# CIN kernel: shorter head set and earlier quad-shared path, reordered chunk loop, start-up loads, warm-up matmuls and pooling schedule

A Trainium2 kernel in Tile, reviewed for correctness before it was run.

## The reference

~~~python
import numpy as np
import jax
import jax.numpy as jnp
def _softmax(x, axis=-1):
    return jax.nn.softmax(x, axis=axis)
def _gelu(x):
    return jax.nn.gelu(x, approximate=True)
def _silu(x):
    return jax.nn.silu(x)
def _sigmoid(x):
    return jax.nn.sigmoid(x)
def _layernorm(x, axis=-1, eps=1e-5):
    m = jnp.mean(x, axis=axis, keepdims=True)
    v = jnp.var(x, axis=axis, keepdims=True)
    return (x - m) / jnp.sqrt(v + eps)
def _scatter_add(tgt, idx, src, axis=0):
    return tgt.at[idx].add(src)
def _segment_sum(src, seg, n):
    return jax.ops.segment_sum(src, seg, n)
kernel_name = 'mk_rec_standalone_d1_rec_5a0562'
def setup_inputs(seed: int = 0):
    np.random.seed(seed)
    _w = jnp.asarray
    def _rec_inputs():
        import jax
        import jax.numpy as jnp
        _rk = jax.random.key(seed)
        r_x = -0.000520686 + 1.00062 * jax.random.normal(jax.random.fold_in(_rk, 1), (1024, 64, 16), jnp.float32)
        return r_x
    r_x = _rec_inputs()
    def _L0_rec_setup():
        import jax, jax.numpy as jnp
        import numpy as np
        B, F, E = (2048, 64, 16)
        CROSS = [128, 128, 128]
        def _cin_forward(x, Ws, bs, fc_w, fc_b, split_half=True):
            x0 = x
            h = x
            xs = []
            n = len(Ws)
            for i in range(n):
                z = jnp.einsum('bfe,bge->bfge', x0, h)
                Bn, f0, fh, e = z.shape
                z = z.reshape(Bn, f0 * fh, e)
                y = jnp.einsum('oc,bce->boe', Ws[i], z) + bs[i][None, :, None]
                if split_half and i != n - 1:
                    half = y.shape[1] // 2
                    x_i, h = (y[:, :half, :], y[:, half:, :])
                else:
                    x_i, h = (y, y)
                xs.append(x_i)
            pooled = jnp.sum(jnp.concatenate(xs, axis=1), axis=2)
            return pooled @ fc_w.T + fc_b
        key = jax.random.key(seed)
        ks = jax.random.split(key, 16)
        x = jax.random.normal(ks[0], (B, F, E), dtype=jnp.float32)
        prev = F
        ws, bs = ([], [])
        fc_in = 0
        for i, out_ch in enumerate(CROSS):
            in_ch = F * prev
            s = 1.0 / np.sqrt(in_ch)
            ws.append(jax.random.uniform(ks[1 + 2 * i], (out_ch, in_ch), jnp.float32, -s, s))
            bs.append(jax.random.uniform(ks[2 + 2 * i], (out_ch,), jnp.float32, -s, s))
            if i != len(CROSS) - 1:
                out_ch //= 2
            prev = out_ch
            fc_in += prev
        sfc = 1.0 / np.sqrt(fc_in)
        fc_w = jax.random.uniform(ks[10], (1, fc_in), jnp.float32, -sfc, sfc)
        fc_b = jax.random.uniform(ks[11], (1,), jnp.float32, -sfc, sfc)
        return {'x': x, 'W0': ws[0], 'b0': bs[0], 'W1': ws[1], 'b1': bs[1], 'W2': ws[2], 'b2': bs[2], 'fc_w': fc_w, 'fc_b': fc_b}
    _L0_rec_all = _L0_rec_setup()
    _L0_rec_in = {k: v for k, v in _L0_rec_all.items() if k in ('W0', 'b0', 'W1', 'b1', 'W2', 'b2', 'fc_w', 'fc_b', )}
    del _L0_rec_all
    return {
        "r_x": r_x,
        "L0_rec_W0": _L0_rec_in["W0"],
        "L0_rec_b0": _L0_rec_in["b0"],
        "L0_rec_W1": _L0_rec_in["W1"],
        "L0_rec_b1": _L0_rec_in["b1"],
        "L0_rec_W2": _L0_rec_in["W2"],
        "L0_rec_b2": _L0_rec_in["b2"],
        "L0_rec_fc_w": _L0_rec_in["fc_w"],
        "L0_rec_fc_b": _L0_rec_in["fc_b"],
    }
def reference(r_x, L0_rec_W0, L0_rec_b0, L0_rec_W1, L0_rec_b1, L0_rec_W2, L0_rec_b2, L0_rec_fc_w, L0_rec_fc_b):
    import jax
    import jax.numpy as jnp
    def _L0_rec_ref(x, W0, b0, W1, b1, W2, b2, fc_w, fc_b):
        import jax, jax.numpy as jnp
        import numpy as np
        B, F, E = (2048, 64, 16)
        CROSS = [128, 128, 128]
        def _cin_forward(x, Ws, bs, fc_w, fc_b, split_half=True):
            x0 = x
            h = x
            xs = []
            n = len(Ws)
            for i in range(n):
                z = jnp.einsum('bfe,bge->bfge', x0, h)
                Bn, f0, fh, e = z.shape
                z = z.reshape(Bn, f0 * fh, e)
                y = jnp.einsum('oc,bce->boe', Ws[i], z) + bs[i][None, :, None]
                if split_half and i != n - 1:
                    half = y.shape[1] // 2
                    x_i, h = (y[:, :half, :], y[:, half:, :])
                else:
                    x_i, h = (y, y)
                xs.append(x_i)
            pooled = jnp.sum(jnp.concatenate(xs, axis=1), axis=2)
            return pooled @ fc_w.T + fc_b
        return _cin_forward(x, [W0, W1, W2], [b0, b1, b2], fc_w, fc_b)
    y = _L0_rec_ref(r_x, L0_rec_W0, L0_rec_b0, L0_rec_W1, L0_rec_b1, L0_rec_W2, L0_rec_b2, L0_rec_fc_w, L0_rec_fc_b)
    return y
~~~

## The kernel before

This version passed the check below.

~~~python
from contextlib import ExitStack
import concourse.bass as bass
import concourse.tile as tile
from concourse import mybir
from concourse._compat import with_exitstack
F32 = mybir.dt.float32
AF = mybir.ActivationFunctionType
ALU = mybir.AluOpType
AX = mybir.AxisListType
F = 64
E = 16
B = 1024
CB = 32
N = CB * E
NCH = B // CB
NI = 4
NJ = 4
NT = NI * NJ
XR = 128 + NI
EXT = 96
HEAD = [4, 5, 6, 0, 1]
NF = len(HEAD)
KEPT = HEAD[-2:]
NV = 200
FIRST = 8
SQ = slice(96, 128)
@with_exitstack
def cin_kernel(ctx, tc, xra, xrb, xh, wh, w0r, w1h, w2t, wx1, wx0, vec, out):
    nc = tc.nc
    ctx.enter_context(tc.manual_schedule())
    const = ctx.enter_context(tc.tile_pool(name="const", bufs=1))
    setup = ctx.enter_context(tc.tile_pool(name="setup", bufs=1))
    xp = ctx.enter_context(tc.tile_pool(name="xp", bufs=3))
    zp = ctx.enter_context(tc.tile_pool(name="zp", bufs=12))
    sp = ctx.enter_context(tc.tile_pool(name="sp", bufs=2))
    ps = ctx.enter_context(tc.tile_pool(name="ps", bufs=2, space=bass.MemoryType.PSUM))
    dr = ctx.enter_context(tc.tile_pool(name="dr", bufs=1, space=bass.MemoryType.DRAM))
    halves = [slice(0, F), slice(F, 128)]
    def const_tile(name, shape):
        return const.tile(shape, F32, tag=name, name=name)
    def z_tile(name):
        return zp.tile([128, NI, N], F32, tag="z", name=name)
    def flat_tile(name):
        return z_tile(name).rearrange("p i n -> p (i n)")
    def set_tile(name):
        return setup.tile([128, NI * N], F32, tag="set", name=name)
    vs = const_tile("vs", [128, NV])
    nc.scalar.dma_start(out=vs, in_=vec)
    fc2, bh1, bh2 = vs[:, 0:1], vs[:, 1:2], vs[0:64, 2:3]
    bcol, fcol, fcb = vs[:, 3:5], vs[:, 5:7], vs[0:2, 7:8]
    w0ds, fcr = vs[:, 8:72], vs[:, 72:200]
    fv2 = const_tile("fv2", [128, 32])
    nc.scalar.copy(fv2, fc2.to_broadcast([128, 32]))
    pick = const_tile("pick", [128, 4])
    nc.gpsimd.memset(pick, 0.0)
    for k in range(4):
        nc.gpsimd.memset(pick[32 * k : 32 * k + 1, k : k + 1], 1.0)
    ones = const_tile("ones", [128, 2])
    nc.gpsimd.memset(ones, 0.0)
    nc.gpsimd.memset(ones[0:64, 0:1], 1.0)
    nc.gpsimd.memset(ones[64:128, 1:2], 1.0)
    w_all = const_tile("w_all", [128, NT + 1, 192])
    w_sq = const_tile("w_sq", [128, 192])
    v1w = const_tile("v1w", [128, F])
    bd = const_tile("bd", [128, 128])
    nc.gpsimd.memset(w_all[:, NT, :], 0.0)
    nc.gpsimd.memset(bd, 0.0)
    xas, xbs, zls, xxs = {}, {}, {}, {}
    def load_xa(c, at=slice(0, NI)):
        if c not in xas or at.start == 0:
            xas[c] = xp.tile([128, NI, N], F32, tag="xa", name=f"xa_{c}")
        nc.sync.dma_start(
            out=xas[c][:, at, :],
            in_=bass.AP(
                tensor=xra.tensor, offset=c * XR * N + at.start * N,
                ap=[[N, 128], [1, (at.stop - at.start) * N]],
            ),
        )
    def load_chunk(c):
        load_xa(c)
        xb = xp.tile([128, NJ, N], F32, tag="xb", name=f"xb_{c}")
        nc.sync.dma_start(out=xb, in_=xrb[c])
        xbs[c] = [xb[:, j, :] for j in range(NJ)]
    c0, c1, c2, c3, c4 = HEAD
    xb0 = z_tile("xb0")
    w0t = z_tile("w0t")
    w2s = [flat_tile(f"w2_{k}") for k in range(2)]
    w1s = set_tile("w1s")
    load_xa(c0, slice(0, 2))
    nc.sync.dma_start(out=xb0[:, 0, :], in_=xh)
    load_xa(c0, slice(2, 4))
    nc.sync.dma_start(out=w0t[:, 0, :], in_=wh)
    nc.sync.dma_start(out=xb0[:, 1:NJ, :], in_=xrb[c0][:, 1:NJ, :])
    nc.sync.dma_start(out=w0t[:, 1:NJ, :], in_=w0r)
    xbs[c0] = [xb0[:, j, :] for j in range(NJ)]
    w0s = [w0t[:, j, :].rearrange("p (i v g) -> p i v g", v=2, g=F) for j in range(NJ)]
    load_chunk(c1)
    for k in range(2):
        nc.sync.dma_start(out=w2s[k], in_=w2t[k])
    load_chunk(c2)
    nc.sync.dma_start(out=w1s, in_=w1h)
    acc = const_tile("acc", [128, 2, NCH // 2, CB])
    hb = const_tile("hb", [128, NF, N // 2])
    accs, uus, zs, ys = {}, {}, {}, {}
    def new_acc(c, n=N):
        accs[c] = ps.tile([128, n], F32, tag="acc", name=f"acc_{c}", bufs=4)
    def product(c, j, pieces=1):
        zs[c, j] = z_tile(f"z_{c}_{j}")
        n = NI // pieces
        for i in range(0, NI, n):
            nc.vector.tensor_tensor(
                zs[c, j][:, i : i + n, :], xas[c][:, i : i + n, :],
                xbs[c][j].unsqueeze(1).to_broadcast([128, n, N]), ALU.mult,
            )
        if j == NJ - 1:
            nc.scalar.activation(zs[c, j][SQ, 0, :], xas[c][SQ, 0, :], AF.Square)
    def squares(c):
        zls[c] = xp.tile([128, N], F32, tag="zl", name=f"zl_{c}", bufs=4)
        nc.scalar.activation(zls[c][0:64], xas[c][0:64, 0, :], AF.Square)
    def last_tile(c):
        if c < FIRST:
            squares(c)
            nc.scalar.copy(zls[c][64:128], xas[c][64:128, 0, :])
        else:
            if c % 4 == 0:
                zls[c // 4] = xp.tile([128, N], F32, tag="zl", name=f"sq_{c}", bufs=4)
            at = 32 * (c % 4)
            nc.scalar.activation(zls[c // 4][at : at + 32], xas[c][0:32, 0, :], AF.Square)
        if c % 2 == 0:
            xxs[c // 2] = sp.tile([128, N], F32, tag="xx", name=f"xx_{c}", bufs=4)
        to = halves[c % 2]
        nc.scalar.copy(xxs[c // 2][to], xas[c][to, 0, :])
    def w_cols(c):
        return slice(64, 192) if c >= FIRST and c % 2 else slice(0, 128)
    def contract(c, j):
        for i in range(NI):
            t = j * NI + i
            nc.tensor.matmul(
                accs[c], w_all[:, t, w_cols(c)], zs[c, j][:, i, :],
                start=(t == 0 and (c < FIRST or c % 4 < 2)),
                stop=(t == NT - 1 and c >= FIRST and c % 4 >= 2),
            )
    def contract_last(c):
        nc.tensor.matmul(accs[c], w_all[:, NT, 0:128], zls[c], start=False, stop=True)
    def contract_shared(first):
        for r in range(4):
            c, at = first + r, slice(32 * r, 32 * r + 32)
            nc.tensor.matmul(
                accs[c], w_sq[at, w_cols(c)], zls[first // 4][at], start=(r >= 2), stop=(r < 2),
                tile_position=(32 * r, 0),
            )
        for k in (first // 2, first // 2 + 1):
            ys[k] = ps.tile([128, N], F32, tag="y", name=f"y_{k}")
            for n in range(2):
                c, rows, q = 2 * k + n, halves[n], halves[1 - n]
                nc.tensor.matmul(
                    accs[c][q], v1w[rows], xxs[k][rows], start=False, stop=(c % 4 < 2),
                    skip_group_check=True,
                )
            for rows in halves:
                nc.tensor.matmul(ys[k][rows], bd[rows, rows], xxs[k][rows], start=True, stop=True)
    H2 = N // 2
    def half_contract(c, part, j):
        cols = slice(part * F, (part + 1) * F)
        rows = slice(0, F) if part == 0 and j == NJ else slice(0, 128)
        for t in (NT,) if j == NJ else range(j * NI, (j + 1) * NI):
            z = zls[c] if t == NT else zs[c, j][:, t % NI, :]
            for n in range(2):
                nc.tensor.matmul(
                    accs[c][halves[n]], w_all[rows, t, cols], z[rows, n * H2 : (n + 1) * H2],
                    start=(t == 0), stop=(t == NT),
                )
    def keep_h1(c):
        nc.scalar.activation(hb[:, HEAD.index(c), :], accs[c], AF.Identity, bias=bh1)
    def uu_tile(k):
        if k not in uus:
            uus[k] = sp.tile([128, 2, N], F32, tag="uu", name=f"uu_{k}")
        return uus[k]
    def factors(c):
        uu = uu_tile(c // 2)[halves[c % 2], 0, :]
        if c in HEAD:
            for n in range(2):
                at = halves[n]
                nc.vector.tensor_tensor(
                    uu[:, n * H2 : (n + 1) * H2], accs[c][at], hb[at, HEAD.index(c), :], ALU.mult
                )
            return
        h = halves[c % 2 if c >= FIRST else 0]
        q = sp.tile([128, N], F32, tag="q", name=f"q_{c}")
        nc.scalar.copy(q[h], accs[c][64 - h.start : 128 - h.start])
        nc.vector.scalar_tensor_tensor(uu, accs[c][h], bh1[h], q[h], ALU.add, ALU.mult)
    def v0x(k):
        ys[k] = ps.tile([128, N], F32, tag="y", name=f"y_{k}")
        nc.tensor.matmul(ys[k], bd, xxs[k], start=True, stop=True)
    def x_v0x(k):
        nc.vector.scalar_tensor_tensor(uu_tile(k)[:, 1, :], ys[k], cx, xxs[k], ALU.add, ALU.mult)
    def sums(k, rows=slice(0, 128), parts=slice(0, 2)):
        nc.vector.tensor_reduce(
            acc[rows, parts, k, :],
            uus[k][rows, parts].rearrange("p k (b e) -> p k b e", e=E),
            AX.X,
            ALU.add,
        )
    def h1_weights(j):
        nc.vector.tensor_tensor(
            w_all[:, j * NI : (j + 1) * NI, 0:64], w0s[j][:, :, 0, :], w0s[j][:, :, 1, :], ALU.add
        )
    new_acc(c0, H2)
    squares(c0)
    for j in range(NJ):
        product(c0, j, 2 if j == 0 else 1)
        if j == NJ - 1:
            nc.vector.memset(w0s[j][SQ, 0, 1, :], 0.0)
        h1_weights(j)
    nc.vector.tensor_copy(w_all[0:32, NT, 0:64], w0ds[0:32])
    for j in range(NJ + 1):
        half_contract(c0, 0, j)
    keep_h1(c0)
    squares(c1)
    load_chunk(c3)
    v2r = flat_tile("v2r")[:, 0:1024].rearrange("p (n c) -> p n c", n=2)
    v2t = const_tile("v2t", [128, F])
    for n in range(2):
        pv = ps.tile([128, 512], F32, tag="set", name=f"pv2_{n}")
        for k in range(4):
            nc.tensor.matmul(
                pv[32 * k : 32 * k + 32], fv2, w2s[n][:, k * 512 : (k + 1) * 512],
                start=True, stop=True,
                tile_position=(0, 32 * k),
            )
        nc.scalar.copy(v2r[:, n, :], pv)
    new_acc(c1, H2)
    for j in range(NJ - 1):
        product(c1, j)
    for j in range(2):
        half_contract(c1, 0, j)
    pt = ps.tile([128, F // 4, 4], F32, tag="acc", name="pt", bufs=4)
    v2q = v2r.rearrange("p n (s o) -> p (n s) o", o=F)
    for q in range(F // 4):
        for to in halves:
            nc.tensor.matmul(pt[to, q, :], v2q[:, q, :], pick, start=True, stop=True)
    nc.scalar.copy(v2t, pt.rearrange("p q k -> p (q k)"))
    product(c1, NJ - 1)
    half_contract(c1, 0, 2)
    load_chunk(c4)
    m_sb = z_tile("m_sb")
    pms = [ps.tile([128, N], F32, tag=("set", "y")[m // 2], name=f"pm_{m}") for m in range(NI)]
    for m in (0, 1):
        for n in range(2):
            for h in range(2):
                nc.tensor.matmul(
                    pms[m + 2 * n][halves[h ^ n]], v2t[halves[h]],
                    w1s[halves[h], (m + 2 * n) * N : (m + 2 * n + 1) * N], start=True, stop=True,
                )
    for m in range(NI):
        nc.scalar.copy(m_sb[:, m, :], pms[m])
    for j in range(3, NJ + 1):
        half_contract(c1, 0, j)
    md = dr.tile([EXT, EXT, F], F32, tag="md", name="md")
    row = EXT * F
    def m_ap(f1, f2, dims):
        return bass.AP(tensor=md.tensor, offset=md.offset + f1 * row + f2 * F, ap=dims)
    m_rows = m_sb.rearrange("p m c -> p (m c)")
    for half, queue in enumerate((nc.sync, nc.scalar)):
        queue.dma_start(
            out=m_ap(0, 32 * half, [[row, F], [1, 32 * F]]), in_=m_rows[halves[half]]
        )
    nc.scalar.dma_start(out=m_ap(64, 32, [[row, 32], [1, 32 * F]]), in_=m_rows[64:96])
    nc.sync.dma_start(out=m_ap(32, 64, [[row, 32], [1, 32 * F]]), in_=m_rows[32:64])
    nc.sync.dma_start(out=m_ap(64, 64, [[row, 32], [1, 4 * F]]), in_=m_rows[0:32, 0 : 4 * F])
    nc.sync.dma_start(
        out=m_ap(64, 68, [[row, 4], [4 * F, 7], [1, 4 * F]]),
        in_=m_rows[0:4, 4 * F :].rearrange("p (k c) -> p k c", c=4 * F),
    )
    keep_h1(c1)
    squares(c2)
    for c in KEPT:
        last_tile(c)
    def head(c):
        new_acc(c, H2)
        for j in range(NJ):
            product(c, j)
        for j in range(NJ + 1):
            half_contract(c, 0, j)
        keep_h1(c)
    head(c2)
    ms = set_tile("ms").rearrange("p (v t g) -> p v t g", v=2, g=F)
    def skewed(f1, f2, dims):
        at = len(dims) - 2
        return m_ap(f1, f2, dims[:at] + [[row + F, F]] + dims[at:])
    for half in range(2):
        (nc.sync, nc.scalar)[half].dma_start(
            out=ms[halves[half], 0].rearrange("p (j i) g -> p j (i g)", i=NI),
            in_=skewed(16 * half + 4, 0, [[4 * row, NJ], [1, NI * F]]),
        )
    for i in range(NI):
        for half in range(2):
            queue = nc.scalar if half and i < 2 else nc.sync
            queue.dma_start(
                out=ms[halves[half], 1].rearrange("p (j i) g -> p j i g", i=NI)[:, :, i, :],
                in_=skewed(i, 16 * half + 4, [[4 * F, NJ], [1, F]]),
            )
    dg = const_tile("dg", [128, F])
    nc.sync.dma_start(out=dg[SQ], in_=m_ap(32, 32, [[row + F, 32], [1, F]]))
    nc.sync.dma_start(out=w_sq[:, 64:128], in_=m_ap(0, 0, [[0, 4], [row + F, 32], [1, F]]))
    head(c3)
    new_acc(c4, H2)
    for j in range(NJ - 1):
        product(c4, j)
        half_contract(c4, 0, j)
    nc.vector.tensor_tensor(w_all[:, 0:NT, 64:128], ms[:, 0], ms[:, 1], ALU.add)
    nc.vector.tensor_copy(w_all[SQ, (NJ - 1) * NI, 64:128], dg[SQ])
    nc.vector.tensor_copy(w_all[0:32, NT, 64:128], w_sq[0:32, 64:128])
    product(c4, NJ - 1)
    load_chunk(2)
    w1x = flat_tile("w1x")
    nc.sync.dma_start(out=w1x, in_=wx1)
    new_acc(c3, H2)
    for j in range(NJ):
        half_contract(c3, 1, j)
    for j in range(NJ - 1, NJ + 1):
        half_contract(c4, 0, j)
    keep_h1(c4)
    new_acc(c4, H2)
    for j in range(NJ):
        half_contract(c4, 1, j)
    def weigh(w, fc, out):
        nk, n = out.shape[-1], fc.shape[-1]
        w = w.rearrange("p (k c) -> p k c", c=n)
        nc.vector.tensor_tensor(w, w, fc.unsqueeze(1).to_broadcast([128, nk, n]), ALU.mult)
        nc.vector.tensor_reduce(out, w, AX.X, ALU.add)
    last_tile(2)
    for j in range(NJ):
        product(2, j)
    v1h = const_tile("v1h", [128, 32])
    weigh(w1x, fcr[:, 64:128], v1h)
    for to in halves:
        for n in range(2):
            nc.vector.tensor_copy(v1w[to, 32 * n : 32 * n + 32], v1h[halves[n]])
    nc.scalar.copy(w_all[64:128, NT, 64:128], v1w[64:128])
    nc.scalar.copy(w_all[:, 0:NT, 128:192], w_all[:, 0:NT, 0:64])
    for to in (slice(0, 64), slice(128, 192)):
        nc.scalar.copy(w_sq[:, to], w0ds)
    load_chunk(3)
    w0x = flat_tile("w0x")
    nc.sync.dma_start(out=w0x, in_=wx0)
    cx = const_tile("cx", [128, 1])
    pcx = ps.tile([128, 1], F32, tag="set", name="pcx")
    for to in halves:
        nc.tensor.matmul(pcx[to], v2t[0:64], bh2, start=True, stop=True)
    nc.scalar.copy(cx, pcx)
    cst = const_tile("cst", [2, 1])
    pc = ps.tile([2, 1], F32, tag="set", name="pc")
    for j in range(2):
        nc.tensor.matmul(
            pc, fcol[:, j : j + 1].to_broadcast([128, 2]), bcol[:, j : j + 1],
            start=(j == 0), stop=(j == 1),
        )
    nc.scalar.activation(cst, pc, AF.Identity, bias=fcb, scale=float(E))
    last_tile(3)
    for j in range(NJ):
        product(3, j)
    v0h = const_tile("v0h", [128, 32])
    weigh(w0x, fcr[:, 0:64], v0h)
    for to in halves:
        for n in range(2):
            nc.vector.tensor_copy(bd[to, to.start + 32 * n : to.start + 32 * n + 32], v0h[halves[n]])
    NP = NCH // 2
    po = ps.tile([2, NP, CB], F32, tag="set", name="po")
    res = const_tile("res", [2, NP, CB])
    outs = out.rearrange("(k h b) o -> h k (b o)", h=2, b=CB)
    def pool(pairs, part):
        nc.tensor.matmul(
            po[:, pairs, :], ones, acc[:, part, pairs, :],
            start=(part == 1), stop=(part == 0), skip_group_check=True,
        )
    def finish(pairs):
        nc.scalar.activation(res[:, pairs, :], po[:, pairs, :], AF.Identity, bias=cst)
        nc.scalar.dma_start(out=outs[:, pairs, :], in_=res[:, pairs, :])
    order = list(range(2, NCH))
    first, last = slice(0, NP - 1), slice(NP - 1, NP)
    for s, c in enumerate(order):
        k, shared = c // 2, c >= FIRST
        if s + 2 < len(order):
            ahead = order[s + 2]
            load_chunk(ahead)
            last_tile(ahead)
            for j in range(NJ):
                product(ahead, j)
        if not shared or c % 4 < 2:
            new_acc(c, H2 if c in HEAD else N)
        for j in range(NJ):
            if j == 2:
                if s == 0:
                    for n in KEPT:
                        half_contract(n, 1, NJ)
                if s == 1:
                    v0x(0)
                if c % 2 and not shared:
                    v0x(k)
                if s == len(order) - 1:
                    pool(first, 1)
                    pool(first, 0)
            if c in HEAD:
                half_contract(c, 1, j)
            else:
                contract(c, j)
        if c in HEAD:
            half_contract(c, 1, NJ)
        elif not shared:
            contract_last(c)
        elif c % 4 == 1:
            for n in (1, 2):
                new_acc(c + n)
            contract_shared(c - 1)
        if s == len(order) - 1:
            finish(first)
        if s == 0:
            for n in KEPT:
                factors(n)
        elif not shared or c % 4 in (0, 3):
            factors(order[s - 1])
        elif c % 4 == 2:
            factors(c - 2)
            factors(c - 1)
            x_v0x(k - 1)
            x_v0x(k)
        if s == 1:
            x_v0x(0)
            sums(0)
        if c % 2 and not shared:
            x_v0x(k)
        elif s and c % 2 == 0:
            sums(k - 1)
    sums(NP - 1, parts=slice(1, 2))
    sums(NP - 1, slice(0, 64), slice(0, 1))
    pool(last, 1)
    factors(NCH - 1)
    sums(NP - 1, slice(64, 128), slice(0, 1))
    pool(last, 0)
    finish(last)
def kernel(r_x, L0_rec_W0, L0_rec_b0, L0_rec_W1, L0_rec_b1, L0_rec_W2, L0_rec_b2, L0_rec_fc_w, L0_rec_fc_b):
    import numpy as np
    import concourse.bacc as bacc
    from concourse.bass_utils import run_bass_kernel_spmd as run
    p = np.arange(128)[:, None]
    t = np.arange(NT)[None, :]
    f = (p % F + t % NI) % F
    g = (p % F + 16 * (p // F) + 4 * (t // NI + 1)) % F
    x = np.asarray(r_x).reshape(NCH, CB, F, E).transpose(0, 2, 1, 3).reshape(NCH, F, N)
    xra = x[:, np.arange(XR) % F]
    xrb = x[:, g[:, ::NI]]
    w0 = np.asarray(L0_rec_W0).reshape(128, F, F)
    w1 = np.asarray(L0_rec_W1).reshape(128, F, F)
    w2 = np.asarray(L0_rec_W2).reshape(128, F, F)
    w0p = np.stack([w0[64:, f, g], w0[64:, g, f]]).transpose(2, 3, 0, 1)
    d = np.arange(32)
    w0p[SQ, NT - NI, 0] = w0[64:, 32 + d, 32 + d].T
    w0p = w0p.reshape(128, NJ, N)
    w1q = w1[64:].reshape(64, 2, 2, 16 * F)
    w1q = np.stack([w1q[:, :, 0], w1q[:, ::-1, 1]], axis=2).transpose(1, 0, 2, 3).reshape(128, 32 * F)
    b0, b1, b2 = (np.asarray(b) for b in (L0_rec_b0, L0_rec_b1, L0_rec_b2))
    fc = np.asarray(L0_rec_fc_w)[0]
    vec = np.concatenate([
        np.stack([
            fc[128:], np.tile(b0[64:], 2), np.tile(b1[64:], 2), np.concatenate([b0[:64], b1[:64]]),
            b2, fc[:128], fc[128:], np.full(128, np.asarray(L0_rec_fc_b)[0]),
        ], axis=1),
        np.tile(w0[64:, d, d].T, (4, 1)),
        np.tile(fc[:128], (128, 1)),
    ], axis=1)
    def summed(w):
        return w.reshape(w.shape[0], F, 2, 32).transpose(2, 1, 3, 0).reshape(128, -1)
    ins = {
        "xra": xra,
        "xrb": xrb,
        "xh": xrb[HEAD[0], :, 0],
        "wh": w0p[:, 0],
        "w0r": w0p[:, 1:],
        "w1h": w1q,
        "w2t": w2.reshape(128, 2, 8, 4, F).transpose(1, 0, 3, 2, 4).reshape(2, 128, 32 * F),
        "wx1": summed(w1[:64]),
        "wx0": summed(w0[:64]),
        "vec": vec,
    }
    nc = bacc.Bacc("TRN2", target_bir_lowering=False, num_devices=1)
    arrays, args = {}, []
    for name, a in ins.items():
        a = np.ascontiguousarray(a)
        arrays[f"in_{name}"] = a
        args.append(nc.dram_tensor(f"in_{name}", a.shape, mybir.dt.from_np(a.dtype), kind="ExternalInput").ap())
    o = nc.dram_tensor("out_0", (B, 1), F32, kind="ExternalOutput").ap()
    with tile.TileContext(nc) as tc:
        cin_kernel(tc, *args, o)
    r = run(nc, [arrays], core_ids=[0])
    return r.results[0]["out_0"]
~~~

## The change

The head now processes four chunks, `HEAD = [2, 3, 0, 1]`, instead of five. Every chunk from `FIRST = 4` on takes the quad-shared path, so the separate `contract_last` path disappears. Chunks 2 and 3 are revisited after 4 to 7, through `order = [4, 5, 6, 7, 2, 3] + ...`. Twelve matmuls on a zeroed `bd` warm TensorE, the first loads and products are cut finer, and each pair's `sums` follows its last `factors`.

~~~diff
--- before.py
+++ after.py
@@ -17,13 +17,13 @@
 NJ = 4
 NT = NI * NJ
 XR = 128 + NI
 EXT = 96
-HEAD = [4, 5, 6, 0, 1]
+HEAD = [2, 3, 0, 1]
 NF = len(HEAD)
 KEPT = HEAD[-2:]
 NV = 200
-FIRST = 8
+FIRST = 4
 SQ = slice(96, 128)
 @with_exitstack
 def cin_kernel(ctx, tc, xra, xrb, xh, wh, w0r, w1h, w2t, wx1, wx0, vec, out):
     nc = tc.nc
@@ -64,8 +64,11 @@
     v1w = const_tile("v1w", [128, F])
     bd = const_tile("bd", [128, 128])
     nc.gpsimd.memset(w_all[:, NT, :], 0.0)
     nc.gpsimd.memset(bd, 0.0)
+    pw = ps.tile([128, 128], F32, tag="y", name="pw")
+    for k in range(12):
+        nc.tensor.matmul(pw, bd, bd, start=True, stop=True)
     xas, xbs, zls, xxs = {}, {}, {}, {}
     def load_xa(c, at=slice(0, NI)):
         if c not in xas or at.start == 0:
             xas[c] = xp.tile([128, NI, N], F32, tag="xa", name=f"xa_{c}")
@@ -80,17 +83,18 @@
         load_xa(c)
         xb = xp.tile([128, NJ, N], F32, tag="xb", name=f"xb_{c}")
         nc.sync.dma_start(out=xb, in_=xrb[c])
         xbs[c] = [xb[:, j, :] for j in range(NJ)]
-    c0, c1, c2, c3, c4 = HEAD
+    c0, c1, c2, c3 = HEAD
     xb0 = z_tile("xb0")
     w0t = z_tile("w0t")
     w2s = [flat_tile(f"w2_{k}") for k in range(2)]
     w1s = set_tile("w1s")
-    load_xa(c0, slice(0, 2))
+    load_xa(c0, slice(0, 1))
     nc.sync.dma_start(out=xb0[:, 0, :], in_=xh)
+    nc.sync.dma_start(out=w0t[:, 0, :], in_=wh)
+    load_xa(c0, slice(1, 2))
     load_xa(c0, slice(2, 4))
-    nc.sync.dma_start(out=w0t[:, 0, :], in_=wh)
     nc.sync.dma_start(out=xb0[:, 1:NJ, :], in_=xrb[c0][:, 1:NJ, :])
     nc.sync.dma_start(out=w0t[:, 1:NJ, :], in_=w0r)
     xbs[c0] = [xb0[:, j, :] for j in range(NJ)]
     w0s = [w0t[:, j, :].rearrange("p (i v g) -> p i v g", v=2, g=F) for j in range(NJ)]
@@ -103,16 +107,16 @@
     hb = const_tile("hb", [128, NF, N // 2])
     accs, uus, zs, ys = {}, {}, {}, {}
     def new_acc(c, n=N):
         accs[c] = ps.tile([128, n], F32, tag="acc", name=f"acc_{c}", bufs=4)
-    def product(c, j, pieces=1):
-        zs[c, j] = z_tile(f"z_{c}_{j}")
-        n = NI // pieces
-        for i in range(0, NI, n):
-            nc.vector.tensor_tensor(
-                zs[c, j][:, i : i + n, :], xas[c][:, i : i + n, :],
-                xbs[c][j].unsqueeze(1).to_broadcast([128, n, N]), ALU.mult,
-            )
+    def product(c, j, first=0, last=NI):
+        if first == 0:
+            zs[c, j] = z_tile(f"z_{c}_{j}")
+        at = slice(first, last)
+        nc.vector.tensor_tensor(
+            zs[c, j][:, at, :], xas[c][:, at, :],
+            xbs[c][j].unsqueeze(1).to_broadcast([128, last - first, N]), ALU.mult,
+        )
         if j == NJ - 1:
             nc.scalar.activation(zs[c, j][SQ, 0, :], xas[c][SQ, 0, :], AF.Square)
     def squares(c):
         zls[c] = xp.tile([128, N], F32, tag="zl", name=f"zl_{c}", bufs=4)
@@ -136,13 +140,10 @@
         for i in range(NI):
             t = j * NI + i
             nc.tensor.matmul(
                 accs[c], w_all[:, t, w_cols(c)], zs[c, j][:, i, :],
-                start=(t == 0 and (c < FIRST or c % 4 < 2)),
-                stop=(t == NT - 1 and c >= FIRST and c % 4 >= 2),
+                start=(t == 0 and c % 4 < 2), stop=(t == NT - 1 and c % 4 >= 2),
             )
-    def contract_last(c):
-        nc.tensor.matmul(accs[c], w_all[:, NT, 0:128], zls[c], start=False, stop=True)
     def contract_shared(first):
         for r in range(4):
             c, at = first + r, slice(32 * r, 32 * r + 32)
             nc.tensor.matmul(
@@ -184,9 +185,9 @@
                 nc.vector.tensor_tensor(
                     uu[:, n * H2 : (n + 1) * H2], accs[c][at], hb[at, HEAD.index(c), :], ALU.mult
                 )
             return
-        h = halves[c % 2 if c >= FIRST else 0]
+        h = halves[c % 2]
         q = sp.tile([128, N], F32, tag="q", name=f"q_{c}")
         nc.scalar.copy(q[h], accs[c][64 - h.start : 128 - h.start])
         nc.vector.scalar_tensor_tensor(uu, accs[c][h], bh1[h], q[h], ALU.add, ALU.mult)
     def v0x(k):
@@ -206,10 +207,14 @@
             w_all[:, j * NI : (j + 1) * NI, 0:64], w0s[j][:, :, 0, :], w0s[j][:, :, 1, :], ALU.add
         )
     new_acc(c0, H2)
     squares(c0)
-    for j in range(NJ):
-        product(c0, j, 2 if j == 0 else 1)
+    product(c0, 0, 0, 1)
+    h1_weights(0)
+    product(c0, 0, 1, 2)
+    product(c0, 0, 2, 4)
+    for j in range(1, NJ):
+        product(c0, j)
         if j == NJ - 1:
             nc.vector.memset(w0s[j][SQ, 0, 1, :], 0.0)
         h1_weights(j)
     nc.vector.tensor_copy(w_all[0:32, NT, 0:64], w0ds[0:32])
@@ -241,9 +246,8 @@
             nc.tensor.matmul(pt[to, q, :], v2q[:, q, :], pick, start=True, stop=True)
     nc.scalar.copy(v2t, pt.rearrange("p q k -> p (q k)"))
     product(c1, NJ - 1)
     half_contract(c1, 0, 2)
-    load_chunk(c4)
     m_sb = z_tile("m_sb")
     pms = [ps.tile([128, N], F32, tag=("set", "y")[m // 2], name=f"pm_{m}") for m in range(NI)]
     for m in (0, 1):
         for n in range(2):
@@ -294,45 +298,35 @@
             in_=skewed(16 * half + 4, 0, [[4 * row, NJ], [1, NI * F]]),
         )
     for i in range(NI):
         for half in range(2):
-            queue = nc.scalar if half and i < 2 else nc.sync
+            queue = (nc.sync, nc.scalar)[half]
             queue.dma_start(
                 out=ms[halves[half], 1].rearrange("p (j i) g -> p j i g", i=NI)[:, :, i, :],
                 in_=skewed(i, 16 * half + 4, [[4 * F, NJ], [1, F]]),
             )
     dg = const_tile("dg", [128, F])
     nc.sync.dma_start(out=dg[SQ], in_=m_ap(32, 32, [[row + F, 32], [1, F]]))
     nc.sync.dma_start(out=w_sq[:, 64:128], in_=m_ap(0, 0, [[0, 4], [row + F, 32], [1, F]]))
     head(c3)
-    new_acc(c4, H2)
-    for j in range(NJ - 1):
-        product(c4, j)
-        half_contract(c4, 0, j)
     nc.vector.tensor_tensor(w_all[:, 0:NT, 64:128], ms[:, 0], ms[:, 1], ALU.add)
     nc.vector.tensor_copy(w_all[SQ, (NJ - 1) * NI, 64:128], dg[SQ])
     nc.vector.tensor_copy(w_all[0:32, NT, 64:128], w_sq[0:32, 64:128])
-    product(c4, NJ - 1)
-    load_chunk(2)
+    load_chunk(FIRST)
     w1x = flat_tile("w1x")
     nc.sync.dma_start(out=w1x, in_=wx1)
-    new_acc(c3, H2)
-    for j in range(NJ):
-        half_contract(c3, 1, j)
-    for j in range(NJ - 1, NJ + 1):
-        half_contract(c4, 0, j)
-    keep_h1(c4)
-    new_acc(c4, H2)
-    for j in range(NJ):
-        half_contract(c4, 1, j)
+    for c in KEPT:
+        new_acc(c, H2)
+        for j in range(NJ):
+            half_contract(c, 1, j)
     def weigh(w, fc, out):
         nk, n = out.shape[-1], fc.shape[-1]
         w = w.rearrange("p (k c) -> p k c", c=n)
         nc.vector.tensor_tensor(w, w, fc.unsqueeze(1).to_broadcast([128, nk, n]), ALU.mult)
         nc.vector.tensor_reduce(out, w, AX.X, ALU.add)
-    last_tile(2)
+    last_tile(FIRST)
     for j in range(NJ):
-        product(2, j)
+        product(FIRST, j)
     v1h = const_tile("v1h", [128, 32])
     weigh(w1x, fcr[:, 64:128], v1h)
     for to in halves:
         for n in range(2):
@@ -340,9 +334,9 @@
     nc.scalar.copy(w_all[64:128, NT, 64:128], v1w[64:128])
     nc.scalar.copy(w_all[:, 0:NT, 128:192], w_all[:, 0:NT, 0:64])
     for to in (slice(0, 64), slice(128, 192)):
         nc.scalar.copy(w_sq[:, to], w0ds)
-    load_chunk(3)
+    load_chunk(FIRST + 1)
     w0x = flat_tile("w0x")
     nc.sync.dma_start(out=w0x, in_=wx0)
     cx = const_tile("cx", [128, 1])
     pcx = ps.tile([128, 1], F32, tag="set", name="pcx")
@@ -356,11 +350,11 @@
             pc, fcol[:, j : j + 1].to_broadcast([128, 2]), bcol[:, j : j + 1],
             start=(j == 0), stop=(j == 1),
         )
     nc.scalar.activation(cst, pc, AF.Identity, bias=fcb, scale=float(E))
-    last_tile(3)
+    last_tile(FIRST + 1)
     for j in range(NJ):
-        product(3, j)
+        product(FIRST + 1, j)
     v0h = const_tile("v0h", [128, 32])
     weigh(w0x, fcr[:, 0:64], v0h)
     for to in halves:
         for n in range(2):
@@ -376,40 +370,38 @@
         )
     def finish(pairs):
         nc.scalar.activation(res[:, pairs, :], po[:, pairs, :], AF.Identity, bias=cst)
         nc.scalar.dma_start(out=outs[:, pairs, :], in_=res[:, pairs, :])
-    order = list(range(2, NCH))
+    order = [4, 5, 6, 7, 2, 3] + list(range(8, NCH))
     first, last = slice(0, NP - 1), slice(NP - 1, NP)
     for s, c in enumerate(order):
-        k, shared = c // 2, c >= FIRST
+        k, head = c // 2, c in HEAD
         if s + 2 < len(order):
             ahead = order[s + 2]
             load_chunk(ahead)
             last_tile(ahead)
             for j in range(NJ):
                 product(ahead, j)
-        if not shared or c % 4 < 2:
-            new_acc(c, H2 if c in HEAD else N)
+        if head or c % 4 < 2:
+            new_acc(c, H2 if head else N)
         for j in range(NJ):
             if j == 2:
                 if s == 0:
                     for n in KEPT:
                         half_contract(n, 1, NJ)
                 if s == 1:
                     v0x(0)
-                if c % 2 and not shared:
+                if head and c % 2:
                     v0x(k)
                 if s == len(order) - 1:
                     pool(first, 1)
                     pool(first, 0)
-            if c in HEAD:
+            if head:
                 half_contract(c, 1, j)
             else:
                 contract(c, j)
-        if c in HEAD:
+        if head:
             half_contract(c, 1, NJ)
-        elif not shared:
-            contract_last(c)
         elif c % 4 == 1:
             for n in (1, 2):
                 new_acc(c + n)
             contract_shared(c - 1)
@@ -417,22 +409,23 @@
             finish(first)
         if s == 0:
             for n in KEPT:
                 factors(n)
-        elif not shared or c % 4 in (0, 3):
+        elif head or c % 4 in (0, 3):
             factors(order[s - 1])
+            if order[s - 1] % 2:
+                sums(order[s - 1] // 2)
         elif c % 4 == 2:
             factors(c - 2)
             factors(c - 1)
             x_v0x(k - 1)
             x_v0x(k)
+            sums(k - 1)
         if s == 1:
             x_v0x(0)
             sums(0)
-        if c % 2 and not shared:
+        if head and c % 2:
             x_v0x(k)
-        elif s and c % 2 == 0:
-            sums(k - 1)
     sums(NP - 1, parts=slice(1, 2))
     sums(NP - 1, slice(0, 64), slice(0, 1))
     pool(last, 1)
     factors(NCH - 1)
~~~

## The check

The check is the build for the chip, then a run in the instruction-level simulator with its race detector on. The run must end, and the outputs must be finite and agree with the reference within bounds. The ways it can end:

A. it passes
B. a data race: two accesses to the same memory (SBUF, PSUM or DRAM) that nothing orders, a PSUM bank conflict among them
C. a semaphore race: a wait that different increments can meet, or an increment or clear that is not ordered with a wait and can change what the wait sees
D. deadlock or hang: instructions wait on each other for ever, whether the build finds the cycle, the simulator stops, or the run times out
E. NaN or inf turns up in an output or on the way
F. wrong values: finite, but they differ from the reference by more than the check allows
G. a read of memory that was never written or still holds another tile's data, or an access out of bounds
H. the build refuses the kernel: no space, an operand or instruction that the hardware rules do not allow, or a check of the builder such as low-precision accumulation
I. the chip stops the program with an error

## The review, before the run

**Start-up.** `pw` takes one of the two "y" banks and is never read. `pm_2` and `pm_3` come later on the same in-order engine, so this is safe. `bd` is memset before the warm-up reads, and Tile orders the later `tensor_copy` into it. `load_xa(c0, slice(1, 2))` reuses the tile, because `c0` is already in `xas` and `at.start` is not 0. The product pieces 0:1, 1:2 and 2:4 cover all of `NI`. `h1_weights(0)` needs only `w0t[:, 0, :]`.

**z, xa and xb slots.** The most z tiles needed at once is 12, at s=0 (`z_4`, `z_5`, `z_6`). `z_0` and `z_1` are freed by `half_contract(c, 1, j)` before `product(FIRST, j)`. Each fourth xa or xb load finds its predecessor's readers already issued.

**PSUM.** At c=5 the "acc" tag holds 4, 5, 6 and 7. `acc_0` and `acc_1` were read by `factors(n)` at s=0, so four banks are enough. The "y" tag is tighter. At s=1 `y_0`, `y_2` and `y_3` want two banks, and `y_0`'s reader `x_v0x(0)` is written after `contract_shared(4)`. That reader is on VectorE and needs nothing from `y_3`, so TensorE waits and then continues. The earlier version relied on a similar cross-engine wait: at s=0 it had five "zl" tiles for four slots.

**Pooling.** `sums` runs for pair 0 at s=1, 2 at s=2, 3 at s=4, 1 at s=6, and then each later pair once, except the last, `NP - 1`, which three calls after the loop sum in parts. All of `acc[.., first]` is written before `pool(first, ...)`. `uu` needs at most two slots. `hb` indices follow `HEAD`.

**`zls`, the least trusted place.** The dictionary has two key schemes. Chunks below `FIRST` use `zls[c]`, and the others use `zls[c // 4]`. With `FIRST = 8` the first shared key was 2, set only after `contract_last(2)` had finished. With `FIRST = 4` the first shared key is 1.

- The `KEPT` loop runs `last_tile(1)`, so `zls[1]` is `zl_1`: squares in rows 0:64, x in rows 64:128. `head(1)` reads it for part 0.
- Before the main loop, `last_tile(FIRST)` executes `zls[c // 4] = xp.tile(... name=f"sq_{c}" ...)` with c=4. `zls[1]` is now `sq_4`.
- At s=0, j=2, `half_contract(n, 1, NJ)` for n=1 takes `z = zls[c]`, which is `sq_4`. `rows` is 0:128, because part is 1.

By then `sq_4` has rows 0:32 from chunk 4, 32:64 from chunk 5, and 64:96 from chunk 6 (`ahead` at s=0). Rows 96:128 belong to chunk 7, whose `last_tile(7)` comes at s=1. The matmul therefore reads 32 partitions that this tile has not written.

Tile orders the later chunk 7 write after this read, so there is no race. The bytes are whatever the slot held. If the slot was `zl_3`'s or the unread first `zl_0`'s, only rows 0:64 were ever written, and rows 96:128 hold the simulator's NaN fill. If it was `zl_1`'s, already released because its handle is lost, they are an earlier tile's data.

The weights there do not hide it: `w_all[64:128, NT, 64:128]` holds `v1w`. Rows 0:96 would also be wrong for chunk 1.

The same collision recurs. At s=4 `last_tile(8)` sets `zls[2] = sq_8` before `half_contract(2, 1, NJ)`, when only rows 0:32 of `sq_8` are written. Key 3 is safe, since `sq_12` appears at s=8.

The remaining doubt is the form of the report: a refused read of unwritten or stale bytes, or a NaN in `acc_1`. Finite wrong values would need stale bytes to be readable.

A 1%, B 2%, C 1%, D 4%, E 31%, F 5%, G 54%, H 1%, I 1%

Forecast: G.

## The result

The version read memory that it had not written, or went out of bounds.

~~~text
RuntimeError: Attempt to read data for sbuf tensor sq_4_504 (id: 58) accessed memory that's partially uninitialized
~~~

## The repair

A later version passed the same check. Against the failing version:

~~~diff
--- before.py
+++ after.py
@@ -68,7 +68,7 @@
     pw = ps.tile([128, 128], F32, tag="y", name="pw")
     for k in range(12):
         nc.tensor.matmul(pw, bd, bd, start=True, stop=True)
-    xas, xbs, zls, xxs = {}, {}, {}, {}
+    xas, xbs, zls, xxs, sqs = {}, {}, {}, {}, {}
     def load_xa(c, at=slice(0, NI)):
         if c not in xas or at.start == 0:
             xas[c] = xp.tile([128, NI, N], F32, tag="xa", name=f"xa_{c}")
@@ -127,9 +127,9 @@
             nc.scalar.copy(zls[c][64:128], xas[c][64:128, 0, :])
         else:
             if c % 4 == 0:
-                zls[c // 4] = xp.tile([128, N], F32, tag="zl", name=f"sq_{c}", bufs=4)
+                sqs[c // 4] = xp.tile([128, N], F32, tag="zl", name=f"sq_{c}", bufs=4)
             at = 32 * (c % 4)
-            nc.scalar.activation(zls[c // 4][at : at + 32], xas[c][0:32, 0, :], AF.Square)
+            nc.scalar.activation(sqs[c // 4][at : at + 32], xas[c][0:32, 0, :], AF.Square)
         if c % 2 == 0:
             xxs[c // 2] = sp.tile([128, N], F32, tag="xx", name=f"xx_{c}", bufs=4)
         to = halves[c % 2]
@@ -147,7 +147,7 @@
         for r in range(4):
             c, at = first + r, slice(32 * r, 32 * r + 32)
             nc.tensor.matmul(
-                accs[c], w_sq[at, w_cols(c)], zls[first // 4][at], start=(r >= 2), stop=(r < 2),
+                accs[c], w_sq[at, w_cols(c)], sqs[first // 4][at], start=(r >= 2), stop=(r < 2),
                 tile_position=(32 * r, 0),
             )
         for k in (first // 2, first // 2 + 1):
~~~

## Which parts matter

Each of these was run through the same check:

- only the part of the repair at lines 71 to 71 (from `xas, xbs, zls, xxs = {}, {}, {}, {}`) of the failing version: read memory that it had not written, or went out of bounds, as before

## Why

**Fault.** `zls` is one Python dictionary with two meanings for its keys. For `c < FIRST`, `squares` stores a per-chunk tile with `zls[c] = xp.tile(...)`. For later chunks, `last_tile` stores one tile per group of four with `zls[c // 4] = xp.tile(... name=f"sq_{c}" ...)`. `half_contract` picks its operand with `z = zls[c] if t == NT else ...`, so it gets whichever tile was stored last under that key.

**Before the change.** The key ranges already overlapped (0 to 7 per chunk, 2 upward per group). With `FIRST = 8` and ascending `order`, though, the first group tile, `sq_8` under key 2, was made at s=4. Chunk 2 had been finished by `contract_last(2)` at s=0. The later keys were separated in time in the same way.

**After the change.** `FIRST = 4` makes the first group key 1, while chunk 1 is in `KEPT` and still has a read to come. In code order:

1. The `KEPT` loop runs `last_tile(1)`, so `zls[1]` is `zl_1`.
2. `head(c3)`, with c3 = 1, reads it for part 0.
3. `last_tile(FIRST)` replaces `zls[1]` with `sq_4` and writes rows 0:32.
4. `last_tile(FIRST + 1)` writes rows 32:64. At s=0 `last_tile(ahead)`, with ahead = 6, writes rows 64:96.
5. At s=0, j=2, `half_contract(n, 1, NJ)` with n=1 reads `zls[1]`, now `sq_4`. `rows` is 0:128, because part is 1.
6. Rows 96:128 are written only by `last_tile(7)`, at s=1.

A quarter of the tile is unwritten at the read. That matches the message, which names `sq_4_504` and says "partially uninitialized". No synchronisation is missing: Tile orders accesses to the tile it is handed, and it was handed the wrong one.

By the code, key 2 collides as well. At s=4 `last_tile(8)` stores `sq_8` under `zls[2]` before `half_contract(2, 1, NJ)`, and only rows 0:32 of it are written by then. The run stopped at `sq_4`, so this second collision was not seen. Key 3 is safe: `sq_12` is made at s=8, and chunk 3 is finished at s=5.

**Repair.** It moves the group tiles to their own dictionary, `sqs`. The two lines in `last_tile` that store and fill the tile do the work: `zls[1]` and `zls[2]` then keep the per-chunk tiles that `half_contract` wants. The line in `contract_shared` must follow, since it reads the group tile. Without it, `zls[first // 4]` would return a per-chunk tile for the first groups (not run).

Line 71 alone failed as before: it creates `sqs` and nothing uses it. It is needed by the other lines but has no effect by itself. The three other lines were not run separately.

This is a cure, not a silencing. The tag "zl" with `bufs=4`, the schedule and the check are untouched, and the matmul now reads chunk 1's own squares and x. The full repair passed, which also covers the collision on key 2.

**Not settled.** The message names the tile but not the reading instruction. The reader is identified from the code. Which earlier tile's slot `sq_4` occupied is not shown either.

## On a chip

By the code it would do harm: the part 1 contraction of chunk 1 would use squares of other chunks and, in rows 96:128, whatever bytes the slot held, times the nonzero `v1w` weights. The outputs of chunk 1, and of chunk 2 through key 2, would then be wrong, and nothing shown suggests that the chip would report it. This rests on the code alone; no chip run is shown.

## The review in hindsight

The review named the cause, the read and the letter. The deciding step was to write down the keys of `zls` for both schemes and replay the stores in code order: "`zls[1]` is now `sq_4`". It then counted which quarter was unwritten at s=0, j=2, and the tool named that same tile.

It also found the second collision, on key 2, which the run did not reach.

One small inexactness: it says "Rows 0:96 would also be wrong for chunk 1". As data that is true. For the result, rows 32:64 meet zero weights, because `w_all[:, NT, :]` is cleared and columns 64:128 are filled only in rows 0:32 and 64:128. Of rows 0:96, rows 0:32 and 64:96 are the ones that would corrupt the sum; rows 96:128, with the unwritten bytes, meet `v1w` weights too.

Its 31% for NaN was a doubt about how the read would be reported, not about the cause. The message settles that the read itself is refused.

## What to carry to other kernels

When a change moves a threshold or a loop order, list every Python dictionary that holds tile handles and write out its keys under each branch. Two key schemes in one dictionary may be kept apart only by the order of time. For each lookup, replay the last store under that key. Tile orders accesses to the tile it is given and cannot tell that the handle belongs to another chunk.
